# A change to a kernel

A Trainium2 kernel in raw Bass. Each change is traced through the code before it is run; then its result is given, and at the end why.

## The inputs

From the reference program:

~~~python
kernel_name = 'mk_flamingo_gated_d1_seqx_r4_0a0707'
~~~

The reference program's inputs, by name, type and shape:

~~~text
x: float32 [4, 1024, 256]
ctx_768: float32 [4, 154, 192]
mask_BxS2_bk0: bool [4, 154]
g_xattn: float32 [1]
g_ffn: float32 [1]
L0_xattn_W_q: float32 [256, 512]
L0_xattn_W_k: float32 [192, 512]
L0_xattn_W_v: float32 [192, 512]
L0_xattn_W_o: float32 [512, 256]
L0_xattn_b_o: float32 [256]
L0_ffn_gate_w: float32 [32, 256]
L0_ffn_e_bias: float32 [32]
L0_ffn_up_w: float32 [32, 128, 256]
L0_ffn_down_w: float32 [32, 256, 128]
L0_ffn_shared_up_w: float32 [512, 256]
L0_ffn_shared_down_w: float32 [256, 512]
~~~

## The kernel

This version passes the check below. Parts that the changes do not touch are left out, as marked.

~~~python
from contextlib import ExitStack
import concourse.bass as bass
from concourse import mybir
F32 = mybir.dt.float32
BF16 = mybir.dt.bfloat16
I32 = mybir.dt.int32
U32 = mybir.dt.uint32
U8 = mybir.dt.uint8
ALU = mybir.AluOpType
ACT = mybir.ActivationFunctionType
AX_X = mybir.AxisListType.X
P = 128
EPS = 1e-5
BIG = 3.0e38
RSQRT_MAGIC = 1597463007.0
ROUTED_SCALE = 2.5
N_TOK, D = 4096, 256
NB, J = 4, 154
NH, DH, INNER = 8, 64, 512
KC, MC = D // P, INNER // P
NE, NG, GE, TOPG, TOPK = 32, 8, 4, 4, 6
NT = N_TOK // P
TB = 4
NBLK = NT // TB
JP = 160
NCH = NH * JP // P
N_WIN = 8
BANK_H = (3, 2, 3)
BANK_0 = (0, 3, 5)
HALVES = ((0, 4), (1, 5), (2, 6), (3, 7))
REGION = N_TOK + P
N_TILES = 224
N_PAIRS = N_TILES // 2
DUMMY = NE * REGION
WIN = P + J + P
V_SIZE = N_WIN * P
V_AT = NT * D
K_AT = V_AT + NB * V_SIZE
PROB_AT = K_AT + MC * NB * J
Q_AT = PROB_AT + NCH * P
ATT_AT = Q_AT + MC * P
TAIL = NE * 512
RING_BANKS = (0, 1, 2, 3, 4, 5, 7)
FIRST_Q = 11
HEAD_ORDER = ((0, 0), (1, 1), (0, 1), (1, 2), (2, 2), (3, 3), (2, 3), (3, 4), (4, 5), (5, 6), (4, 6), (5, 7), (6, 7),
              (7, 8), (6, 8), (7, 9))
C_EYE, C_IOTA, C_BASE, C_TRI, C_CUM, C_TILE, C_EXP, C_SEG, C_PAD, C_DST = 0, 128, 160, 192, 320, 448, 672, 673, 674, 675
C_ALL = C_DST + TB * TOPK
PAUSE = 320
R_ID, R_W, R_TO, R_BASE, ROW = D, D + TOPK, D + 2 * TOPK, D + 3 * TOPK, D + 3 * TOPK + 2
GAP = 5
DVE_NORM = tuple(t for t in range(10, NT) if t % 4 in (2, 3))
ROW_0 = DUMMY - TOPK * N_TOK
SEG_END = (4, 8, 12, 16, 20, 24, 28, 30, 31, NT)
NSEG = len(SEG_END)
NTAB = -(-NSEG // 4)
TABLES = [(4 * a, min(4, NSEG - 4 * a) * NE) for a in range(NTAB)]
DONE = [-(-((TOPK * P * t + NE * (P - 1)) // P) // 2) for t in SEG_END[:-1]]
PART_LOAD = {DONE[g] + 4 + 3 * i: 4 * g + i for g in range(6) for i in range(4)}
PART_LOAD.update({DONE[6] + 4 + 2 * i: 24 + i for i in range(4)})
STORED = sum(p + 13 < N_PAIRS for p in PART_LOAD)
N_EARLY, N_LAST = len(PART_LOAD), NT - SEG_END[6]
SHARED_STEP = {2 + 5 * i: i for i in range(8 * (NBLK - GAP) - TB)}
def flamingo_block(nc, x, ctx_t, mask, g_xattn, g_ffn, w_q, w_k, w_v, w_o, b_o, gate_t, e_bias,
# ... lines 65 to 67 left out
    rows = nc.dram_tensor("routed_rows", [DUMMY + NE * P + P, ROW], F32, kind="Internal").ap()
    parts = nc.dram_tensor("token_parts", [TOPK * N_TOK + N_TILES * P, D], F32, kind="Internal").ap()
    part_tiles = parts[0:TOPK * N_TOK, :].rearrange("(t p k) d -> t p (k d)", p=P, k=TOPK)
    with ExitStack() as ctx:
        def sb(name, shape, dt):
            return ctx.enter_context(nc.sbuf_tensor(name, shape, dt))
        def sem(name):
            return ctx.enter_context(nc.semaphore(name))
        ps = ctx.enter_context(nc.psum_tensor("ps", [P, 8, 512], F32))
# ... lines 77 to 183 left out
        end_i = sb("end_i", [1, NE], I32)
        flat = hid[:, :, :, :].rearrange("p a s n -> p (a s n)")
        wk, wv, wq, wo = [flat[:, i * 1024:(i + 1) * 1024].rearrange("p (c n) -> p c n", c=n)
                          for i, n in enumerate((2, 2, KC, MC))]
        ctx_w = mid[:, 0:2 * NB * WIN].rearrange("p (c b w) -> p c b w", c=2, b=NB)
        s_x = [sem(f"x_loaded_{i}") for i in range(4)]
        s_wk = sem("key_weights_loaded")
        s_wv = sem("value_weights_loaded")
        s_ctx = [sem(f"context_loaded_{i}") for i in range(2)]
        s_wq = sem("query_output_weights_loaded")
        s_const = sem("constants_loaded")
        s_mrow = sem("mask_row_loaded")
        s_sh = sem("shared_weights_loaded")
        s_we = [sem(f"expert_weights_loaded_{i}") for i in range(3)]
        s_clr = sem("buffers_cleared")
        s_ready = sem("constants_ready")
        s_tanh = sem("tanh_ready")
        s_mask = sem("mask_row_ready")
        s_wos = sem("output_weights_scaled")
        s_xb = sem("output_bias_added")
        s_mp = sem("map_psum")
        s_ma = sem("map_saved_by_act")
        s_mv = sem("map_saved_by_dve")
        s_xn1 = sem("normed_1")
        s_x1p = sem("normed_1_t_psum")
        s_x1t = sem("normed_1_t")
        s_qp = sem("queries_psum")
        s_q = sem("queries")
        s_sc = sem("scores_psum")
        s_half = sem("bank_1_writes_of_row_half")
        s_max = sem("max_ready")
        s_exp = sem("exp_ready")
        s_rs = sem("sum_inverted")
        s_pn = sem("prob_ready")
        s_pnv = sem("prob_ready_by_dve")
        s_ptp = sem("prob_t_psum")
        s_pt = sem("prob_t")
        s_hp = sem("heads_out_t_psum")
        s_at = sem("heads_out_t")
        s_av = sem("attn_out_psum")
        s_x1 = sem("residual_ready")
        s_xn2 = sem("normed_2")
        s_x2p = sem("normed_2_t_psum")
        s_x2t = sem("normed_2_t")
        s_up = sem("shared_hidden_psum")
        s_relu = sem("shared_relu")
        s_h = sem("shared_hidden")
        s_dn = sem("shared_out_psum")
        s_acc = sem("shared_added")
        s_dn2 = sem("late_shared_out_psum")
        s_acc2 = sem("late_shared_added")
        s_lg = sem("logits_psum")
        s_le = sem("logits_exp")
        s_lt = sem("logits_exp_t_psum")
        s_sel = sem("selection_ready")
        s_rk = sem("rank_psum")
        s_rkr = sem("rank_taken")
        s_slot = sem("slots_ready")
        s_sca = [sem(f"rows_scattered_{i}") for i in range(3)]
        s_cnt = sem("counts_psum")
        s_til = sem("tiles_ready")
        s_cum = sem("tiles_cumulated_psum")
        s_pst = sem("tile_compare_ready")
        s_tab = sem("tile_table_psum")
        s_end = sem("expert_ends_ready")
        s_row = sem("tile_table_ready")
        s_zf = sem("padding_cleared")
# ... lines 251 to 267 left out
        def normed_blk(b):
            return norm_sets[b % 3 if b < NBLK - 1 else 3]
        def normed(t):
            return normed_blk(t // TB)[:, t % TB, :]
        block = ctx.enter_context(nc.Block())
        def map_groups():
            for b in range(0, NB, 2):
                for m in range(MC):
                    yield "k", b // 2, m
                for i in range(2):
                    for n in range(2):
                        yield "v", b + i, n
        groups = list(map_groups())
        def saved(eng, g):
            return (g + 2) // 2 if eng == 0 else (g + 1) // 2
        @block.sync
        def _(sp):
# ... lines 285 to 299 left out
            sp.dma_start(w_exp[:, 16:NE, :], w_moe[:, 16:NE, :]).then_inc(s_we[2], 16)
            sp.wait_ge(s_end, 1)
            regs = [[sp.alloc_register(f"sp_row_{i}_{j}") for j in range(4)] for i in range(4)]
            for q in range(NE // 4):
# ... lines 304 to 312 left out
            def load_rows(p):
                if p % 2 == 0:
                    sp.load(regs[p // 2 % 4], row_i[0:1, 2 * p:2 * p + 4])
                if p >= 6:
                    sp.wait_ge(s_xtp, p - 5)
                    sp.wait_ge(s_pick, (p - 6) // 2 + 1)
                for j in range(2):
                    at = sp.snap(regs[p // 2 % 4][p % 2 * 2 + j], min_val=0, max_val=DUMMY + NE * P)
                    sp.dma_start(ring[:, p % 6, j, :], rows[bass.ds(at, P), :]).then_inc(s_ld[p % 6], 16)
            def store(t):
                sp.wait_ge(s_fin, t + 1)
                sp.dma_start(out_tiles[t], x_all[:, t, :]).then_inc(s_st, 16)
# ... lines 325 to 329 left out
            for i in range(N_LAST):
                t = NT - N_LAST + i
                if t in SEG_END:
                    done = DONE[SEG_END.index(t) + 1] if t < SEG_END[-2] else N_PAIRS
                    for j in range(8):
                        sp.wait_ge(s_ys[j], 32 * -(-(done - j) // 8))
# ... lines 336 to 340 left out
        def _(pool):
# ... lines 342 to 354 left out
            def add_bias(t):
                if t % 8 == 0:
                    pool.wait_ge(s_x[t // 8], 16)
                nc.gpsimd.tensor_tensor(x_all[:, t, :], x_in[:, t, :], bias_o[:], ALU.add).then_inc(s_xb, 1)
# ... lines 359 to 361 left out
            def normalise(T):
                pool.wait_ge(s_rs, T + 1)
                p3 = prob[T % 3].rearrange("p (h j) -> p h j", h=NH)[:, :, 0:J]
                nc.gpsimd.tensor_tensor(p3, p3, rsum[:, T % 2, :].unsqueeze(2).broadcast_to([P, NH, J]),
                                        ALU.mult).then_inc(s_pn, 1)
            paused = [0]
            def pause():
                if paused[0]:
                    pool.wait_ge(s_pause, paused[0])
                else:
                    pool.wait_ge(s_xb, NT)
                paused[0] += 1
                nc.gpsimd.memset(bias_o[:].bitcast(BF16)[:, 0:PAUSE], 0.0).then_inc(s_pause, 1)
            def scatter(i):
                t, k = i // TOPK, i % TOPK
                if t % TB == 0 and k == 0:
                    pool.wait_ge(s_slot, t // TB + 1)
                nc.gpsimd.indirect_dma_start(
                    rows, bass.IndirectOffsetOnAxis(ap=slots[:, t, k:k + 1], axis=0), normed(t), None
                ).then_inc(s_sca[t // TB % 3], 16)
                pause()
# ... lines 383 to 398 left out
                for j in range(2):
                    nc.gpsimd.indirect_dma_start(
                        parts, bass.IndirectOffsetOnAxis(ap=place[:, p // 2 % 8, p % 2 * 2 + j:p % 2 * 2 + j + 1], axis=0),
                        y_sb[p % 8][:, j * D:(j + 1) * D], None,
                        bounds_check=bound, oob_is_err=False).then_inc(s_ys[p % 8], 16)
                    pause()
        @block.scalar
        def _(act):
            A = nc.scalar
            for b in range(0, NB, 2):
                for c in range(2):
                    act.dma_start(ctx_w[:, c, b:b + 2, P:P + J],
                                  ctx_t[:, c, b * J:(b + 2) * J].rearrange("p (b j) -> p b j", b=2)).then_inc(s_ctx[b // 2], 16)
            act.dma_start(gates[:, 0:1], g_xattn.partition_broadcast(P)).then_inc(s_const, 16)
            act.dma_start(gates[:, 1:2], g_ffn.partition_broadcast(P)).then_inc(s_const, 16)
            act.dma_start(cst[:], consts).then_inc(s_const, 16)
            act.dma_start(bias_o[:], b_o.partition_broadcast(P)).then_inc(s_const, 16)
            act.dma_start(bias_e[:], e_bias.partition_broadcast(P)).then_inc(s_const, 16)
            act.dma_start(gate_w[:], gate_t).then_inc(s_const, 16)
            act.dma_start(mask_u8, mask.rearrange("b j -> (b j)").partition_broadcast(P)).then_inc(s_mrow, 16)
            act.wait_ge(s_const, 16 * 6)
            A.activation(tanh_g[:], gates[:], ACT.Tanh).then_inc(s_tanh, 1)
            act.drain()
            def save_x1t(T):
                act.wait_ge(s_x1p, T + 1)
                A.activation(x1t[:, :, :].rearrange("p c n -> p (c n)"), ps[:, 6, 0:256], ACT.Copy).then_inc(s_x1t, 1)
            def save_q(T):
                act.wait_ge(s_qp, T + 1)
                A.activation(q_t[:, :, :].rearrange("p m n -> p (m n)"), ps[:, 6, :], ACT.Copy).then_inc(s_q, 1)
            for g, (kind, b, n) in enumerate(groups):
                if g % 2:
                    continue
                bank = RING_BANKS[g % 7]
                act.wait_ge(s_mp, g + 1)
                if g == FIRST_Q + 1:
                    save_x1t(0)
                if g == FIRST_Q + 3:
                    save_q(0)
                if g == 8:
                    act.wait_ge(s_wq, 32)
                    A.activation(wo, wo, ACT.Copy, scale=tanh_g[:, 0:1]).then_inc(s_wos, 1)
                if kind == "k":
                    A.activation(k_all[:, n, 2 * b * J:2 * (b + 1) * J], ps[:, bank, 0:2 * J], ACT.Copy,
                                 scale=DH ** -0.5).then_inc(s_ma, 1)
                else:
                    A.activation(v_all[b][:, 512 * n:512 * n + 512], ps[:, bank, :], ACT.Copy).then_inc(s_ma, 1)
            def exps(T, q):
                act.wait_ge(s_max, 3 * T + q + 1)
                if q == 0 and T >= 3:
                    act.wait_ge(s_ptp, 3 * T - 6)
                for i in range(BANK_H[q]):
                    h = BANK_0[q] + i
                    ins = A.activation(prob[T % 3][:, h * JP:h * JP + J], ps[:, q, i * J:(i + 1) * J], ACT.Exp,
                                       bias=nmax[:, T % 2, h:h + 1], accum_out=esum[:, T % 2, h:h + 1])
                ins.then_inc(s_exp, 1)
            def save_prob_t(T, g):
                act.wait_ge(s_ptp, 3 * T + g + 1)
                if g == 0 and T >= 1:
                    act.wait_ge(s_hp, T)
                n = 256 if g == 2 else 512
                A.activation(prob_t[:, 512 * g:512 * g + n], ps[:, 3 + g % 2, 0:n], ACT.Copy).then_inc(s_pt, 1)
            def save_heads(T):
                act.wait_ge(s_hp, T + 1)
                A.activation(att_t, ps[:, 7, :], ACT.Copy).then_inc(s_at, 1)
            def hidden(i, s):
                act.wait_ge(s_up, 4 * i + s + 1)
                if s == 0 and i >= 2:
                    act.wait_ge(s_dn, 2 * (i - 1))
                h = h_shared[i][:, s, :]
                A.activation(h, ps[:, s, :], ACT.Relu).then_inc(s_relu, 1)
                act.drain()
                A.activation(h, h, ACT.Square).then_inc(s_h, 1)
            def hidden_late(i, s):
                act.wait_ge(s_up, 4 * i + s + 1)
                if s == 0 and i == GAP:
                    act.wait_ge(s_dn, 2 * GAP)
                if s == 0 and i > GAP:
                    act.wait_ge(s_dn2, 4 * (i - GAP))
                h = h_late[:, s, :]
                A.activation(h, ps[:, 4, :], ACT.Relu).then_inc(s_relu, 1)
                act.drain()
                A.activation(h, h, ACT.Square).then_inc(s_h, 1)
            def save_x2t(b, j):
                act.wait_ge(s_x2p, 2 * b + j + 1)
                if b == NBLK - 1:
                    act.wait_ge(s_av, NT)
                A.activation(x2t[b][:, :, 256 * j:256 * j + 256].rearrange("p c (t n) -> p c t n", t=2),
                             ps[:, 5 - j, :].rearrange("p (t c n) -> p c t n", t=2, c=KC), ACT.Copy).then_inc(s_x2t, 1)
            def logits_exp(b):
                act.wait_ge(s_lg, b + 1)
                if b >= 1:
                    act.wait_ge(s_lt, b)
                A.activation(exp_t[:], ps[:, 5, 0:P], ACT.Exp, scale=-1.0).then_inc(s_le, 1)
            for T in range(NT + 3):
                if T >= 3:
                    save_heads(T - 3)
                if T + 1 < NT:
                    save_x1t(T + 1)
                if 2 <= T < NT + 2:
                    save_prob_t(T - 2, 0)
                if T < NT:
                    exps(T, 0)
                if T % 4 == 3 and T >= 7:
                    save_x2t((T - 7) // 4, 0)
                    save_x2t((T - 7) // 4, 1)
                if T < NT:
                    exps(T, 1)
                    exps(T, 2)
                if T + 1 < NT:
                    save_q(T + 1)
                if 2 <= T < NT + 2:
                    save_prob_t(T - 2, 1)
                    save_prob_t(T - 2, 2)
                if T % 4 == 3 and T >= 7:
                    logits_exp((T - 7) // 4)
            act.wait_ge(s_av, NT)
            for i in range(2):
                for s in range(4):
                    hidden(i, s)
            save_x2t(7, 0)
            save_x2t(7, 1)
            logits_exp(7)
            for i in range(2, GAP):
                for s in range(4):
                    hidden(i, s)
            def save_rows_t(p):
                act.wait_ge(s_xtp, p + 1)
                A.activation(xt[:, p % 2, :], ps[:, p % 2, :], ACT.Copy).then_inc(s_xts, 1)
            regs = [[act.alloc_register(f"act_exp_{i}_{j}") for j in range(4)] for i in range(2)]
            def copy_up(p):
                if p == 0:
                    act.wait_ge(s_row, 1)
                    for i in range(3):
                        act.wait_ge(s_we[i], 16)
                if p % 2 == 0:
                    act.load(regs[p // 2 % 2], exp_i[0:1, 2 * p:2 * p + 4])
                for j in range(2):
                    e = act.snap(regs[p // 2 % 2][p % 2 * 2 + j], min_val=0, max_val=NE - 1)
                    ins = A.activation(w_up[p % 2][:, j, :], w_exp[:, bass.ds(e, 1), 0:256].rearrange("p a n -> p (a n)"), ACT.Copy)
                ins.then_inc(s_ewu, 1)
            def save_out(p):
                act.wait_ge(s_edn, p + 1)
                act.wait_ge(s_pick, p // 2 + 1)
                if p >= 8:
                    act.wait_ge(s_ys[p % 8], 32 * (p // 8))
                for j in range(2):
                    ins = A.activation(y_sb[p % 8][:, j * D:(j + 1) * D], ps[:, 6, j * D:(j + 1) * D], ACT.Copy,
                                       scale=pair_w[:, p // 2 % 8, j, 0:1])
                ins.then_inc(s_ey[0], 1)
            def load_parts(t):
                if t in (0, *SEG_END):
                    done = DONE[(0, *SEG_END).index(t)]
                    for i in range(8):
                        act.wait_ge(s_ys[i], 32 * -(-(done - i) // 8))
                if t == 0:
                    act.wait_ge(s_dn, 2 * GAP)
                if t >= 3:
                    act.wait_ge(s_fin, t - 2)
                act.dma_start(parts_sb[t % 3].rearrange("p k d -> p (k d)"), part_tiles[t]).then_inc(s_pl[t % 3], 16)
# ... lines 558 to 574 left out
        def _(dve):
            V = nc.vector
            def newton(var, y, a, half, tmp):
                V.tensor_scalar(a, var, EPS, None, ALU.add)
                V.tensor_scalar(half, var, EPS, -0.5, ALU.add, ALU.mult)
                dve.drain()
                V.tensor_scalar(tmp.bitcast(I32), a.bitcast(I32), 1, None, ALU.logical_shift_right)
                dve.drain()
                V.tensor_scalar(y.bitcast(I32), tmp.bitcast(I32), -1.0, RSQRT_MAGIC, ALU.mult, ALU.add)
                dve.drain()
                for _ in range(3):
                    V.tensor_tensor(a, y, y, ALU.mult)
                    dve.drain()
                    V.tensor_tensor(a, a, half, ALU.mult)
                    dve.drain()
                    V.scalar_tensor_tensor(y, a, 1.5, y, ALU.add, ALU.mult)
                    dve.drain()
            dve.wait_ge(s_const, 16 * 6)
            dve.wait_ge(s_tanh, 1)
            dve.wait_ge(s_mrow, 16)
            V.tensor_scalar(mask_bf[:].rearrange("p b j -> p (b j)"), mask_u8, -1.0, BIG / DH, ALU.add, ALU.mult).then_inc(s_mask, 1)
            V.tensor_copy(tri_bf[:], cst[:, C_TRI:C_TRI + P])
            V.tensor_scalar(bias_o[:], bias_o[:], tanh_g[:, 0:1], None, ALU.mult)
            dve.wait_ge(s_clr, 1)
            V.memset(pad_row[:, R_BASE:R_BASE + 1], 1.0).then_inc(s_ready, 1)
            def stats(t):
                dve.wait_ge(s_x[t // 8], 16)
                for i in range(2):
                    V.bn_stats(st1[:, t % 4 + i, :], x_in[:, t + i, :])
                dve.drain()
                for i in range(2):
                    V.bn_aggr(mv1[:, t + i, :], st1[:, t % 4 + i, :])
            def norm_in_scale(a, b):
                dve.drain()
                n = slice(a, b)
                newton(mv1[:, n, 1], rstd1[:, n], nwt[:, 0, n], nwt[:, 1, n], nwt[:, 2, n])
            def norm_in(T):
                if T >= 2:
                    dve.wait_ge(s_x1p, T - 1)
                V.tensor_scalar(x_n1[:, T % 2, :], x_in[:, T, :], mv1[:, T, 0:1], rstd1[:, T:T + 1],
                                ALU.subtract, ALU.mult).then_inc(s_xn1, 1)
            for g, (kind, b, n) in enumerate(groups):
                if g % 2 == 0:
                    continue
                bank = RING_BANKS[g % 7]
                dve.wait_ge(s_mp, g + 1)
                if kind == "k":
                    V.tensor_scalar(k_all[:, n, 2 * b * J:2 * (b + 1) * J], ps[:, bank, 0:2 * J], DH ** -0.5, None,
                                    ALU.mult).then_inc(s_mv, 1)
                else:
                    V.tensor_copy(v_all[b][:, 512 * n:512 * n + 512], ps[:, bank, :]).then_inc(s_mv, 1)
                if g == 3:
                    stats(0)
                    stats(2)
                    norm_in_scale(0, 4)
                    norm_in(0)
                    norm_in(1)
                if g == 11:
                    stats(4)
                    stats(6)
                    norm_in_scale(4, 8)
            def maxima(T, q):
                dve.wait_ge(s_sc, 3 * T + q + 1)
                h, n = BANK_0[q], BANK_H[q]
                V.tensor_reduce(nmax[:, T % 2, h:h + n], ps[:, q, 0:n * J].rearrange("p (a j) -> p a j", a=n),
                                op=ALU.max, axis=AX_X, negate=True).then_inc(s_max, 1)
            def invert(T):
                dve.wait_ge(s_exp, 3 * T + 3)
                V.reciprocal(rsum[:, T % 2, :], esum[:, T % 2, :]).then_inc(s_rs, 1)
            def normalise(T):
                p3 = prob[T % 3].rearrange("p (h j) -> p h j", h=NH)[:, :, 0:J]
                V.tensor_tensor(p3, p3, rsum[:, T % 2, :].unsqueeze(2).broadcast_to([P, NH, J]), ALU.mult).then_inc(s_pnv, 1)
            def residual(T):
                dve.wait_ge(s_av, T + 1)
                dve.wait_ge(s_xb, T + 1)
                V.tensor_tensor(x_all[:, T, :], ps[:, 7, 0:D], x_all[:, T, :], ALU.add).then_inc(s_x1, 1)
                dve.drain()
                V.bn_stats(st2[:], x_all[:, T, :])
                dve.drain()
                V.bn_aggr(mv2[:, T % (2 * TB), :], st2[:])
            def norm_out(b):
                mv, y = mv2[:, b % 2 * TB:(b % 2 + 1) * TB, :], rstd2[:]
                a, half, tmp = [nwt[:, i, 0:TB] for i in range(3)]
                r, w = normed_blk(max(b - 1, 0)), weight[:]
                dve.drain()
                V.tensor_scalar(a, mv[:, :, 1], EPS, None, ALU.add)
                V.tensor_scalar(half, mv[:, :, 1], EPS, -0.5, ALU.add, ALU.mult)
# ... lines 662 to 671 left out
                if b >= 1:
                    V.tensor_scalar(total[:], total[:], 1e-20, None, ALU.add)
                dve.drain()
                V.tensor_tensor(a, y, y, ALU.mult)
                if b >= 1:
                    V.reciprocal(total[:], total[:])
                dve.drain()
                V.tensor_tensor(a, a, half, ALU.mult)
                if b >= 1:
                    V.tensor_scalar(total[:], total[:], tanh_g[:, 1:2], ROUTED_SCALE, ALU.mult, ALU.mult)
                dve.drain()
                V.scalar_tensor_tensor(y, a, 1.5, y, ALU.add, ALU.mult)
                if b >= 1:
                    V.tensor_tensor(r[:, :, R_W:R_W + TOPK], w, total[:].unsqueeze(2).broadcast_to([P, TB, TOPK]),
                                    ALU.mult).then_inc(s_slot, 1)
                dve.drain()
                for _ in range(2):
                    V.tensor_tensor(a, y, y, ALU.mult)
                    dve.drain()
                    V.tensor_tensor(a, a, half, ALU.mult)
                    dve.drain()
                    V.scalar_tensor_tensor(y, a, 1.5, y, ALU.add, ALU.mult)
                    dve.drain()
                if 3 <= b < NBLK - 1:
                    dve.wait_ge(s_x2p, 2 * (b - 2))
                    dve.wait_ge(s_sca[b % 3], 16 * 24 * (b // 3))
                for i in range(TB):
                    T = TB * b + i
                    V.tensor_scalar(normed(T)[:, 0:D], x_all[:, T, :], mv[:, i, 0:1], rstd2[:, i:i + 1],
                                    ALU.subtract, ALU.mult).then_inc(s_xn2, 1)
            def add_shared(i, h):
                dve.wait_ge(s_dn, 2 * i + h + 1)
                x2 = x_all[:, TB * i + 2 * h:TB * i + 2 * h + 2, :].rearrange("p t d -> p (t d)")
                V.scalar_tensor_tensor(x2, ps[:, 6 + h, :], tanh_g[:, 1:2], x2, ALU.mult, ALU.add).then_inc(s_acc, 1)
            def add_late(t):
                dve.wait_ge(s_dn2, t - TB * GAP + 1)
                V.scalar_tensor_tensor(x_all[:, t, :], ps[:, 5, t % 2 * D:(t % 2 + 1) * D], tanh_g[:, 1:2], x_all[:, t, :],
                                       ALU.mult, ALU.add).then_inc(s_acc2, 1)
            first, other, low, chosen = [grp[:, i, :, :] for i in range(4)]
            def router_groups(b):
                dve.wait_ge(s_lt, b + 1)
                V.tensor_scalar(score[:].rearrange("p t e -> p (t e)"), ps[:, 5, 0:P], 1.0, None, ALU.add)
                dve.drain()
                V.reciprocal(score[:], score[:])
                dve.drain()
                V.tensor_tensor(biased[:], score[:], bias_e[:].unsqueeze(1).broadcast_to([P, TB, NE]), ALU.add)
                dve.drain()
                V.tensor_tensor(mx[:], biased[:, :, 0:NE:2], biased[:, :, 1:NE:2], ALU.max)
                V.tensor_tensor(mn[:], biased[:, :, 0:NE:2], biased[:, :, 1:NE:2], ALU.min)
# ... lines 721 to 840 left out
            dve.wait_ge(s_cnt, 1)
            V.scalar_tensor_tensor(end_i[:], ps[0:1, 4, 32:32 + NE], -1.0, base_e[0:1, :], ALU.add, ALU.add).then_inc(s_end, 1)
            V.tensor_scalar(tiles_i, ps[:, 4, 0:4 * NTAB], float(P - 1), None, ALU.add)
            dve.drain()
# ... lines 845 to 891 left out
            def relu_square(p):
                dve.wait_ge(s_eup, p + 1)
                h, r = ps[:, 2 + p % 2, 0:256], relu[p % 2]
                V.tensor_scalar(r, h, 0.0, None, ALU.max)
                dve.drain()
                V.scalar_tensor_tensor(h_t[:, p % 2, :], h, 0.0, r, ALU.max, ALU.mult).then_inc(s_eht, 1)
            def save_out(p):
                dve.wait_ge(s_edn, p + 1)
                if p >= 8:
                    dve.wait_ge(s_ys[p % 8], 32 * (p // 8))
                w = pair_w[:, p // 2 % 8, 2:4, 0]
                V.tensor_tensor(y_sb[p % 8].rearrange("p (j d) -> p j d", j=2),
                                ps[:, 7, :].rearrange("p (j d) -> p j d", j=2),
                                w.unsqueeze(2).broadcast_to([P, 2, D]), ALU.mult).then_inc(s_ey[1], 1)
            def add_parts(t, step):
                g = parts_sb[t % 3]
                if step == 0:
                    dve.wait_ge(s_pl[t % 3], 16 * (t // 3 + 1))
                    V.tensor_tensor(g[:, 0:3, :], g[:, 0:3, :], g[:, 3:6, :], ALU.add)
                elif step == 1:
                    V.tensor_tensor(g[:, 0, :], g[:, 0, :], g[:, 1, :], ALU.add)
                    V.tensor_tensor(x_all[:, t, :], x_all[:, t, :], g[:, 2, :], ALU.add)
                else:
                    V.tensor_tensor(x_all[:, t, :], x_all[:, t, :], g[:, 0, :], ALU.add).then_inc(s_fin, 1)
            pick_rows(0)
# ... lines 917 to 935 left out
                add_late(t)
            dve.drain()
            for t in range(NT - N_LAST, NT):
                g = sums[:, t - NT + N_LAST, :, :]
                dve.wait_ge(s_pl2[t - NT + N_LAST], 16)
                V.tensor_tensor(g[:, 0, :], g[:, 0, :], g[:, 1, :], ALU.add)
                dve.drain()
                V.tensor_tensor(x_all[:, t, :], x_all[:, t, :], g[:, 0, :], ALU.add)
                dve.drain()
                dve.wait_ge(s_pp, t - NT + N_LAST + 1)
                V.tensor_tensor(x_all[:, t, :], ps[:, t % 4, 0:D], x_all[:, t, :], ALU.add).then_inc(s_fin, 1)
        @block.tensor
        def _(pe):
            M = nc.tensor.matmul
            pe.wait_ge(s_clr, 1)
            pe.wait_ge(s_wk, 16)
            def normed_1_t(T):
                pe.wait_ge(s_xn1, T + 1)
                if T == 0:
                    pe.wait_ge(s_ready, 1)
                else:
                    pe.wait_ge(s_q, T)
                for c in range(KC):
                    ins = nc.tensor.transpose(ps[:, 6, c * P:(c + 1) * P], x_n1[:, T % 2, c * P:(c + 1) * P], ident)
                ins.then_inc(s_x1p, 1)
            def queries(T):
                pe.wait_ge(s_x1t, T + 1)
                for m in range(MC):
                    for c in range(KC):
                        ins = M(ps[:, 6, m * P:(m + 1) * P], wq[:, c, m * P:(m + 1) * P], x1t[:, c, :],
                                start=c == 0, stop=c == KC - 1, skip_group_check=True)
                ins.then_inc(s_qp, 1)
            for g, (kind, b, n) in enumerate(groups):
                bank = RING_BANKS[g % 7]
                if g >= 7:
                    pe.wait_ge((s_ma, s_mv)[(g - 7) % 2], saved((g - 7) % 2, g - 7))
                if kind == "k":
                    if n == 0:
                        pe.wait_ge(s_ctx[b], 32)
                    for c in range(2):
                        ins = M(ps[:, bank, 0:2 * J], wk[:, c, n * P:(n + 1) * P], ctx_w[:, c, 2 * b:2 * b + 2, P:P + J],
                                start=c == 0, stop=c == 1)
                else:
                    if b == 0 and n == 0:
                        pe.wait_ge(s_wv, 16)
                    for w in range(4 * n, 4 * n + 4):
                        h, ch = w // 2, (w + 1) // 2
                        win = P + ch * P - h * JP
                        for c in range(2):
                            ins = M(ps[:, bank, w % 4 * P:(w % 4 + 1) * P], ctx_w[:, c, b, win:win + P],
                                    wv[:, c, :].rearrange("p (g n) -> p g n", g=2)[:, :, h * DH:(h + 1) * DH],
                                    start=c == 0, stop=c == 1, skip_group_check=True)
                ins.then_inc(s_mp, 1)
                if g == FIRST_Q:
                    normed_1_t(0)
                if g == FIRST_Q + 2:
                    pe.wait_ge(s_wq, 32)
                    queries(0)
            normed_1_t(1)
            pe.wait_ge(s_ma, saved(0, len(groups) - 1))
            pe.wait_ge(s_mv, saved(1, len(groups) - 1))
            pe.wait_ge(s_mask, 1)
            def bank_free(T, q):
                if T >= 1:
                    pe.wait_ge(s_exp, 3 * T - 2 + q)
            def mask_row(b, q):
                r = slice(DH, 2 * DH) if q == 2 else slice(0, DH)
                return M(ps[:, q, 0:BANK_H[q] * J].rearrange("p (h j) -> p h j", j=J), ones_bf[r, :],
                         mask_bf[r, b:b + 1, :].broadcast_to([DH, BANK_H[q], J]), start=True, stop=False,
                         skip_group_check=True)
            def head(b, m, half):
                h = HALVES[m][half]
                q = 0 if h < BANK_0[1] else 1 if h < BANK_0[2] else 2
                r = slice(half * DH, (half + 1) * DH)
                at = (h - BANK_0[q]) * J
                return M(ps[:, q, at:at + J], q_t[r, m, :], k_all[r, m, b * J:(b + 1) * J], start=False, stop=True,
                         skip_group_check=True)
            def scores(T):
                b = T // (NT // NB)
                pe.wait_ge(s_q, T + 1)
                bank_free(T, 1)
                mask_row(b, 1).then_inc(s_half, 1)
                bank_free(T, 2)
                mask_row(b, 2)
                mask_row(b, 0)
                head(b, 0, 0)
                pe.wait_ge(s_half, 2 * T + 1)
                head(b, 0, 1).then_inc(s_half, 1)
                head(b, 1, 0)
                head(b, 1, 1)
                head(b, 2, 0).then_inc(s_sc, 1)
                head(b, 2, 1)
                pe.wait_ge(s_half, 2 * T + 2)
                head(b, 3, 0).then_inc(s_sc, 1)
                head(b, 3, 1).then_inc(s_sc, 1)
            def probs_t(T, g):
                if g == 0:
                    early = len([t for t in DVE_NORM if t <= T])
                    if T in DVE_NORM:
                        pe.wait_ge(s_pnv, early)
                    else:
                        pe.wait_ge(s_pn, T + 1 - early)
                    if T >= 1:
                        pe.wait_ge(s_pt, 3 * T)
                elif g == 1:
                    if T >= 5:
                        pe.wait_ge(s_x2t, 2 * ((T - 1) // TB))
                else:
                    pe.wait_ge(s_pt, 3 * T + 1)
                for c in range(4 * g, min(4 * g + 4, NCH)):
                    ins = nc.tensor.transpose(ps[:, (3, 4, 3)[g], c % 4 * P:(c % 4 + 1) * P],
                                              prob[T % 3][:, c * P:(c + 1) * P], ident)
                ins.then_inc(s_ptp, 1)
            def heads_out(T):
                b = T // (NT // NB)
                if T >= 1:
                    pe.wait_ge(s_x1, T)
                for i, (h, c) in enumerate(HEAD_ORDER):
                    if i in (0, 7, 13):
                        pe.wait_ge(s_pt, 3 * T + (0, 7, 13).index(i) + 1)
                    at = (h % 4 + c % 5) * P + h // 4 * DH
                    ins = M(ps[h % 2 * DH:(h % 2 + 1) * DH, 7, h // 2 * P:(h // 2 + 1) * P], v_all[b][:, at:at + DH],
                            prob_t[:, c * P:(c + 1) * P], start=c * P <= h * JP, stop=(c + 1) * P >= h * JP + J,
                            skip_group_check=True)
                ins.then_inc(s_hp, 1)
            def attn_out(T):
                pe.wait_ge(s_at, T + 1)
                if T == 0:
                    pe.wait_ge(s_wos, 1)
                for m in range(MC):
                    ins = M(ps[:, 7, 0:D], att_t[:, m * P:(m + 1) * P], wo[:, m, :], start=m == 0, stop=m == MC - 1,
                            skip_group_check=True)
                ins.then_inc(s_av, 1)
            def normed_2_t(b, j):
                pe.wait_ge(s_xn2, TB * b + 2 * j + 2)
                if j == 1:
                    pe.wait_ge(s_pt, 3 * min(TB * b + 5, NT))
                elif b >= 1:
                    pe.wait_ge(s_rkr, b)
                for i in range(2):
                    T = TB * b + 2 * j + i
                    for c in range(KC):
                        ins = nc.tensor.transpose(ps[:, 5 - j, i * 256 + c * P:i * 256 + (c + 1) * P],
                                                  normed(T)[:, c * P:(c + 1) * P], ident)
                ins.then_inc(s_x2p, 1)
            def logits(b):
                pe.wait_ge(s_x2t, 2 * b + 2)
                for c in range(KC):
                    for i in range(TB):
                        ins = M(ps[i * NE:(i + 1) * NE, 5, 0:P], gate_w[:, c, :], x2t[b][:, c, i * P:(i + 1) * P],
                                start=c == 0, stop=c == KC - 1, skip_group_check=True)
                ins.then_inc(s_lg, 1)
            def logits_t(b):
                pe.wait_ge(s_le, b + 1)
                nc.tensor.transpose(ps[:, 5, 0:P], exp_t[:], ident).then_inc(s_lt, 1)
            def ranks(b):
                pe.wait_ge(s_sel, b + 1)
                if b >= 1:
                    pe.wait_ge(s_slot, b)
                o = ps[:, 5, 0:P].rearrange("p (t e) -> p t e", t=TB)
                M(o, tri_bf[:], sel[:], start=True, stop=False, skip_group_check=True)
                M(o, ones_bf[:], live.unsqueeze(1).broadcast_to([P, TB, NE]), start=False, stop=False, skip_group_check=True)
                for i in range(TB - 1):
                    ins = M(o[:, i + 1:TB, :], ones_bf[:], sel[:, i:i + 1, :].broadcast_to([P, TB - 1 - i, NE]),
                            start=False, stop=i == TB - 2, skip_group_check=True)
                ins.then_inc(s_rk, 1)
            def up(i, s):
                if i == 0 and s == 0:
                    pe.wait_ge(s_sh, 16)
# ... lines 1105 to 1114 left out
            def down(i, h):
                if h == 0:
                    pe.wait_ge(s_h, 4 * i + 4)
                if i == 0:
                    pe.wait_ge((s_q, s_x1)[h], NT)
                else:
                    pe.wait_ge(s_acc, 2 * i - 1 + h)
                for t in (2 * h, 2 * h + 1):
                    for s in range(4):
                        ins = M(ps[:, 6 + h, t % 2 * D:(t % 2 + 1) * D], h_shared[i][:, s, t * P:(t + 1) * P], down_sh[:, s, :],
                                start=s == 0, stop=s == 3, skip_group_check=True)
                ins.then_inc(s_dn, 1)
            def up_late(i, s):
                if s == 0:
                    pe.wait_ge(s_x2t, 2 * i + 2)
                pe.wait_ge(s_relu, 4 * i + s)
                for c in range(KC):
                    ins = M(ps[:, 4, :], up_sh[:, c, s, :], x2t[i][:, c, :], start=c == 0, stop=c == KC - 1)
                ins.then_inc(s_up, 1)
            def down_late(t):
                if t % TB == 0:
                    pe.wait_ge(s_h, t + TB)
                if t > TB * GAP:
                    pe.wait_ge(s_acc2, t - TB * GAP)
                for s in range(4):
                    ins = M(ps[:, 5, t % 2 * D:(t % 2 + 1) * D], h_late[:, s, t % TB * P:(t % TB + 1) * P], down_sh[:, s, :],
                            start=s == 0, stop=s == 3, skip_group_check=True)
                ins.then_inc(s_dn2, 1)
            for T in range(NT + 3):
                if T < NT:
                    scores(T)
                elif T == NT + 1:
                    for s in range(3):
                        up(0, s)
                elif T == NT + 2:
                    up(0, 3)
                if 2 <= T < NT + 2:
                    probs_t(T - 2, 0)
                if T % 4 == 1 and T >= 9:
                    ranks((T - 9) // 4)
                if T % 4 == 3 and T >= 7:
                    normed_2_t((T - 7) // 4, 0)
                    normed_2_t((T - 7) // 4, 1)
                if T >= 3:
                    attn_out(T - 3)
                if T + 1 < NT:
                    queries(T + 1)
                if 2 <= T < NT + 2:
                    probs_t(T - 2, 1)
                    probs_t(T - 2, 2)
                if T % 4 == 3 and T >= 7:
                    logits((T - 7) // 4)
                if 2 <= T < NT + 2:
                    heads_out(T - 2)
                if T % 4 == 3 and T >= 7:
                    logits_t((T - 7) // 4)
                if T + 2 < NT:
                    normed_1_t(T + 2)
            for s in range(4):
                up(1, s)
            down(0, 0)
            normed_2_t(7, 0)
            normed_2_t(7, 1)
            down(0, 1)
            logits(7)
            up(2, 0)
            logits_t(7)
            up(2, 1)
            up(2, 2)
            up(2, 3)
            down(1, 0)
            ranks(7)
            down(1, 1)
            pe.wait_ge(s_slot, NBLK)
            for a, (s, n) in enumerate(TABLES):
# ... lines 1190 to 1223 left out
            def rows_t(p):
                pe.wait_ge(s_ld[p % 6], 32 * (p // 6 + 1))
                if p == 0:
                    pe.wait_ge(s_relu, 4 * GAP)
                for j in range(2):
                    for c in range(KC):
                        ins = nc.tensor.transpose(ps[:, p % 2, j * 256 + c * P:j * 256 + (c + 1) * P],
                                                  ring[:, p % 6, j, c * P:(c + 1) * P], ident)
                ins.then_inc(s_xtp, 1)
            def expert(p, j):
                return pe.snap(regs[p // 2 % 2][p % 2 * 2 + j], min_val=0, max_val=NE - 1)
            def expert_up(p):
                pe.wait_ge(s_xts, p + 1)
                pe.wait_ge(s_ewu, p + 1)
                for j in range(2):
                    for c in range(KC):
                        ins = M(ps[:, 2 + p % 2, j * P:(j + 1) * P], w_up[p % 2][:, j, c * P:(c + 1) * P],
                                xt[:, p % 2, j * 256 + c * P:j * 256 + (c + 1) * P],
                                start=c == 0, stop=c == KC - 1, skip_group_check=True)
                ins.then_inc(s_eup, 1)
# ... lines 1244 to 1259 left out
            for p in range(N_PAIRS + 1):
# ... lines 1261 to 1266 left out
                if p in SHARED_STEP:
                    i, s = GAP + SHARED_STEP[p] // 8, SHARED_STEP[p] % 8
                    if s < 4:
                        up_late(i, s)
                    else:
                        down_late(TB * i + s - 4)
            for t in range(NT - TB, NT):
# ... lines 1274 to 1279 left out
_INS = ["x", "ctx_t", "mask", "g_xattn", "g_ffn", "w_q", "w_k", "w_v", "w_o", "b_o", "gate_t", "e_bias",
        "w_sh", "w_moe", "consts"]
def kernel(x, ctx_768, mask_BxS2_bk0, g_xattn, g_ffn, L0_xattn_W_q, L0_xattn_W_k, L0_xattn_W_v, L0_xattn_W_o,
# ... lines 1283 to 1290 left out
    def by_rows(a, chunks):
        a = np.asarray(a, f32)
        full = np.zeros((chunks * P, a.shape[1]), f32)
        full[:a.shape[0]] = a
        return full.reshape(chunks, P, -1).transpose(1, 0, 2)
    def by_halves(a):
        a = np.asarray(a, f32)
        return a.reshape(a.shape[0], NH, DH)[:, [h for pair in HALVES for h in pair], :].reshape(a.shape[0], -1)
    up, down = np.asarray(L0_ffn_up_w), np.asarray(L0_ffn_down_w)
    ups = up.transpose(2, 0, 1).reshape(KC, P, NE, P).transpose(1, 2, 0, 3).reshape(P, NE, 2 * P)
# ... lines 1301 to 1329 left out
    for name in _INS:
        a = np.ascontiguousarray(arrays[name])
        feeds[f"in_{name}"] = a
        args.append(nc.dram_tensor(f"in_{name}", a.shape, mybir.dt.from_np(a.dtype), kind="ExternalInput").ap())
    out = nc.dram_tensor("out", arrays["x"].shape, F32, kind="ExternalOutput").ap()
# ... lines 1335 to 1338 left out
~~~

## The check

Each version is built for the chip and then run in the instruction-level simulator with its race detector on. The run must end, and the outputs must be finite and agree with the reference within bounds. A version can fail by a data race, a semaphore race, a deadlock, NaN or inf, wrong values, a read of memory that it has not written, or a refusal by the build. The simulator fills memory that was never written with NaN and refuses most reads of bytes that still belong to an earlier tile.

## Change 1, to the kernel above

~~~diff
--- before.py
+++ after.py
@@ -205,20 +205,19 @@
         s_ma = sem("map_saved_by_act")
         s_mv = sem("map_saved_by_dve")
         s_xn1 = sem("normed_1")
-        s_x1p = sem("normed_1_t_psum")
+        s_end = sem("heads_out_and_normed_1_t_psum")
         s_x1t = sem("normed_1_t")
         s_qp = sem("queries_psum")
         s_q = sem("queries")
         s_sc = sem("scores_psum")
-        s_half = sem("bank_1_writes_of_row_half")
+        s_half = sem("bank_1_writes_of_upper_rows")
         s_max = sem("max_ready")
         s_exp = sem("exp_ready")
         s_rs = sem("sum_inverted")
         s_pn = sem("prob_ready")
         s_pnv = sem("prob_ready_by_dve")
-        s_ptp = sem("prob_t_psum")
+        s_ptp = sem("prob_t_first_and_rest_psum")
         s_pt = sem("prob_t")
-        s_hp = sem("heads_out_t_psum")
         s_at = sem("heads_out_t")
         s_av = sem("attn_out_psum")
         s_x1 = sem("residual_ready")
@@ -420,7 +419,7 @@
             A.activation(tanh_g[:], gates[:], ACT.Tanh).then_inc(s_tanh, 1)
             act.drain()
             def save_x1t(T):
-                act.wait_ge(s_x1p, T + 1)
+                act.wait_ge(s_end, T + 1)
                 A.activation(x1t[:, :, :].rearrange("p c n -> p (c n)"), ps[:, 6, 0:256], ACT.Copy).then_inc(s_x1t, 1)
             def save_q(T):
                 act.wait_ge(s_qp, T + 1)
@@ -445,20 +444,21 @@
             def exps(T, q):
                 act.wait_ge(s_max, 3 * T + q + 1)
                 if q == 0 and T >= 3:
-                    act.wait_ge(s_ptp, 3 * T - 6)
+                    act.wait_ge(s_ptp, 2 * T - 4)
                 for i in range(BANK_H[q]):
                     h = BANK_0[q] + i
                     ins = A.activation(prob[T % 3][:, h * JP:h * JP + J], ps[:, q, i * J:(i + 1) * J], ACT.Exp,
                                        bias=nmax[:, T % 2, h:h + 1], accum_out=esum[:, T % 2, h:h + 1])
                 ins.then_inc(s_exp, 1)
             def save_prob_t(T, g):
-                act.wait_ge(s_ptp, 3 * T + g + 1)
+                if g <= 1:
+                    act.wait_ge(s_ptp, 2 * T + g + 1)
                 if g == 0 and T >= 1:
-                    act.wait_ge(s_hp, T)
+                    act.wait_ge(s_end, T + 4)
                 n = 256 if g == 2 else 512
                 A.activation(prob_t[:, 512 * g:512 * g + n], ps[:, 3 + g % 2, 0:n], ACT.Copy).then_inc(s_pt, 1)
             def save_heads(T):
-                act.wait_ge(s_hp, T + 1)
+                act.wait_ge(s_end, T + 5)
                 A.activation(att_t, ps[:, 7, :], ACT.Copy).then_inc(s_at, 1)
             def hidden(i, s):
                 act.wait_ge(s_up, 4 * i + s + 1)
@@ -479,7 +479,7 @@
                 act.drain()
                 A.activation(h, h, ACT.Square).then_inc(s_h, 1)
             def save_x2t(b, j):
-                act.wait_ge(s_x2p, 2 * b + j + 1)
+                act.wait_ge(s_x2p, b + 1)
                 if b == NBLK - 1:
                     act.wait_ge(s_av, NT)
                 A.activation(x2t[b][:, :, 256 * j:256 * j + 256].rearrange("p c (t n) -> p c t n", t=2),
@@ -504,11 +504,11 @@
                 if T < NT:
                     exps(T, 1)
                     exps(T, 2)
-                if T + 1 < NT:
-                    save_q(T + 1)
                 if 2 <= T < NT + 2:
                     save_prob_t(T - 2, 1)
                     save_prob_t(T - 2, 2)
+                if T + 1 < NT:
+                    save_q(T + 1)
                 if T % 4 == 3 and T >= 7:
                     logits_exp((T - 7) // 4)
             act.wait_ge(s_av, NT)
@@ -610,7 +610,7 @@
                 newton(mv1[:, n, 1], rstd1[:, n], nwt[:, 0, n], nwt[:, 1, n], nwt[:, 2, n])
             def norm_in(T):
                 if T >= 2:
-                    dve.wait_ge(s_x1p, T - 1)
+                    dve.wait_ge(s_end, T - 1)
                 V.tensor_scalar(x_n1[:, T % 2, :], x_in[:, T, :], mv1[:, T, 0:1], rstd1[:, T:T + 1],
                                 ALU.subtract, ALU.mult).then_inc(s_xn1, 1)
             for g, (kind, b, n) in enumerate(groups):
@@ -634,7 +634,8 @@
                     stats(6)
                     norm_in_scale(4, 8)
             def maxima(T, q):
-                dve.wait_ge(s_sc, 3 * T + q + 1)
+                if q == 0:
+                    dve.wait_ge(s_sc, T + 1)
                 h, n = BANK_0[q], BANK_H[q]
                 V.tensor_reduce(nmax[:, T % 2, h:h + n], ps[:, q, 0:n * J].rearrange("p (a j) -> p a j", a=n),
                                 op=ALU.max, axis=AX_X, negate=True).then_inc(s_max, 1)
@@ -693,7 +694,7 @@
                     V.scalar_tensor_tensor(y, a, 1.5, y, ALU.add, ALU.mult)
                     dve.drain()
                 if 3 <= b < NBLK - 1:
-                    dve.wait_ge(s_x2p, 2 * (b - 2))
+                    dve.wait_ge(s_x2p, b - 2)
                     dve.wait_ge(s_sca[b % 3], 16 * 24 * (b // 3))
                 for i in range(TB):
                     T = TB * b + i
@@ -957,7 +958,7 @@
                     pe.wait_ge(s_q, T)
                 for c in range(KC):
                     ins = nc.tensor.transpose(ps[:, 6, c * P:(c + 1) * P], x_n1[:, T % 2, c * P:(c + 1) * P], ident)
-                ins.then_inc(s_x1p, 1)
+                ins.then_inc(s_end, 1)
             def queries(T):
                 pe.wait_ge(s_x1t, T + 1)
                 for m in range(MC):
@@ -999,7 +1000,7 @@
                 if T >= 1:
                     pe.wait_ge(s_exp, 3 * T - 2 + q)
             def mask_row(b, q):
-                r = slice(DH, 2 * DH) if q == 2 else slice(0, DH)
+                r = slice(0, DH) if q == 0 else slice(DH, 2 * DH)
                 return M(ps[:, q, 0:BANK_H[q] * J].rearrange("p (h j) -> p h j", j=J), ones_bf[r, :],
                          mask_bf[r, b:b + 1, :].broadcast_to([DH, BANK_H[q], J]), start=True, stop=False,
                          skip_group_check=True)
@@ -1014,20 +1015,18 @@
                 b = T // (NT // NB)
                 pe.wait_ge(s_q, T + 1)
                 bank_free(T, 1)
-                mask_row(b, 1).then_inc(s_half, 1)
+                mask_row(b, 1)
                 bank_free(T, 2)
+                mask_row(b, 0)
                 mask_row(b, 2)
-                mask_row(b, 0)
                 head(b, 0, 0)
-                pe.wait_ge(s_half, 2 * T + 1)
                 head(b, 0, 1).then_inc(s_half, 1)
-                head(b, 1, 0)
-                head(b, 1, 1)
-                head(b, 2, 0).then_inc(s_sc, 1)
-                head(b, 2, 1)
-                pe.wait_ge(s_half, 2 * T + 2)
+                for m in (1, 2):
+                    head(b, m, 0)
+                    head(b, m, 1)
+                head(b, 3, 1)
+                pe.wait_ge(s_half, T + 1)
                 head(b, 3, 0).then_inc(s_sc, 1)
-                head(b, 3, 1).then_inc(s_sc, 1)
             def probs_t(T, g):
                 if g == 0:
                     early = len([t for t in DVE_NORM if t <= T])
@@ -1045,7 +1044,8 @@
                 for c in range(4 * g, min(4 * g + 4, NCH)):
                     ins = nc.tensor.transpose(ps[:, (3, 4, 3)[g], c % 4 * P:(c % 4 + 1) * P],
                                               prob[T % 3][:, c * P:(c + 1) * P], ident)
-                ins.then_inc(s_ptp, 1)
+                if g != 1:
+                    ins.then_inc(s_ptp, 1)
             def heads_out(T):
                 b = T // (NT // NB)
                 if T >= 1:
@@ -1057,7 +1057,8 @@
                     ins = M(ps[h % 2 * DH:(h % 2 + 1) * DH, 7, h // 2 * P:(h // 2 + 1) * P], v_all[b][:, at:at + DH],
                             prob_t[:, c * P:(c + 1) * P], start=c * P <= h * JP, stop=(c + 1) * P >= h * JP + J,
                             skip_group_check=True)
-                ins.then_inc(s_hp, 1)
+                if T + 4 >= NT:
+                    ins.then_inc(s_end, 1)
             def attn_out(T):
                 pe.wait_ge(s_at, T + 1)
                 if T == 0:
@@ -1077,7 +1078,8 @@
                     for c in range(KC):
                         ins = nc.tensor.transpose(ps[:, 5 - j, i * 256 + c * P:i * 256 + (c + 1) * P],
                                                   normed(T)[:, c * P:(c + 1) * P], ident)
-                ins.then_inc(s_x2p, 1)
+                if j == 1:
+                    ins.then_inc(s_x2p, 1)
             def logits(b):
                 pe.wait_ge(s_x2t, 2 * b + 2)
                 for c in range(KC):
@@ -1157,11 +1159,11 @@
                     normed_2_t((T - 7) // 4, 1)
                 if T >= 3:
                     attn_out(T - 3)
-                if T + 1 < NT:
-                    queries(T + 1)
                 if 2 <= T < NT + 2:
                     probs_t(T - 2, 1)
                     probs_t(T - 2, 2)
+                if T + 1 < NT:
+                    queries(T + 1)
                 if T % 4 == 3 and T >= 7:
                     logits((T - 7) // 4)
                 if 2 <= T < NT + 2:
~~~

### Trace

1. The diff, in its order.
 - Names: `s_x1p` and `s_hp` go, and `s_end = sem("heads_out_and_normed_1_t_psum")` comes. `s_half` and `s_ptp` keep their names.
 - `save_x1t` waits on `s_end`.
 - `exps`, `save_prob_t` and `save_heads` get new counts on `s_ptp` and `s_end` (prob, prob_t, banks 3, 4, 7).
 - `save_x2t` waits for `s_x2p` at b + 1 (banks 4, 5).
 - ACT moves `save_q` behind the prob_t copies (bank 6).
 - DVE: `norm_in` waits on `s_end`, `maxima` waits once per T, `norm_out` waits for b - 2.
 - PE: `normed_1_t` increments `s_end`. `mask_row` and `scores` change row halves, order and increments (banks 0 to 2).
 - PE: `probs_t`, `heads_out` and `normed_2_t` increment less often, and `queries` moves behind `probs_t(…, 2)`.

2. Row halves in `scores`. Bank 1 holds heads 3 and 4. Head 4 is `(0, 1)`, upper rows, and head 3 is `(3, 0)`, lower rows. The mask of bank 1 now uses upper rows, the same row tile as head 4, which follows it and increments `s_half`. Head 3 waits for `s_half` T + 1: 1 at T = 0, 17 at T = 16, 32 at T = 31. Bank 0 has heads 0 to 2, all lower, with a lower mask. Bank 2 has heads 5 to 7, all upper, with an upper mask. The Trainium skill's page on TensorE says different row tiles may overlap while matmuls still complete in program order. Bank 1 is the only bank with two row tiles, and its wait separates them.

3. Is one `s_sc` enough for three banks? The increment sits on `head(b, 3, 0)`, the last matmul. Completion in program order covers head 7 in bank 2 and the banks before. DVE waits T + 1 at q = 0, and its later q values follow on the same queue. The next writes are held by `bank_free`: `s_exp` 3T - 1 for bank 1, then 3T before the masks of banks 0 and 2. At T = 1 that is 2 and 3, which are the exps of q = 1 and q = 2. Ordered.

4. `s_ptp` now counts g = 0 and g = 2. After T it is 2T + 2. `exps(3, 0)` waits for 2, all transposes of T = 0; `exps(31, 0)` waits for 58, those of T = 28. `save_prob_t(T, 1)` waits for 2T + 2, so g = 1 and g = 2 are both done, and g = 2 needs only `s_pt` 3T + 1 from the g = 0 copy. No cycle arises, and the g = 2 copy comes behind on the same ACT queue.

5. Moving `queries` and `save_q`: in trip T = 5, PE does `probs_t(3, 1)`, `probs_t(3, 2)`, `queries(6)`. ACT does `save_prob_t(3, 0)`, the exps, `save_prob_t(3, 1)`, `(3, 2)`, `save_q(6)`. The g = 0 copy precedes both, so both queues advance. `normed_1_t(7)` still waits for `s_q` 7 before it overwrites bank 6.

6. `s_x2p` counts once per block. `save_x2t(b, 0)` waits for b + 1, given by the j = 1 transposes. Those wait for `s_pt` 3(4b + 5), which at b = 0 is 15, finished by ACT's trip T = 6, before its trip 7. `norm_out(3)` waits for 1, the transposes of block 0. Part of `norm_out` is left out; the printed wait agrees.

7. Counts intended for `s_end`. `normed_1_t(T)` brings it to T + 1. `heads_out(T)` is followed in the same PE trip by `normed_1_t(T + 4)`, giving T + 5, up to T = 27 (32). For T = 28 to 31 `heads_out` increments itself: 33 to 36. `save_heads(0)` waits for 5, `save_heads(27)` for 32, `save_heads(31)` for 36. `save_prob_t(1, 0)` waits for 5, which implies `heads_out(0)`. The PE-side arithmetic holds.

8. Who else owns this name? The context of the list still contains, further down, `s_end = sem("expert_ends_ready")`. Python binds the name a second time, before any engine block is traced. The first semaphore is left unused, and every `s_end` means the second. That one already has an increment on DVE, `V.scalar_tensor_tensor(end_i[:], …).then_inc(s_end, 1)`, and a wait on SP, `sp.wait_ge(s_end, 1)`.

9. Are the PE, ACT and DVE waits disturbed by the shared use? The DVE increment comes after `dve.wait_ge(s_cnt, 1)`. The count matmuls need all routing blocks, and printed PE code places `pe.wait_ge(s_slot, NBLK)` after the T loop. By then PE has issued 36 increments, so DVE makes it 37. No ACT threshold is borrowed by DVE, and the increments are ordered. A semaphore race is therefore not the clearest description; the SP wait is simply met by the wrong event.

10. What does SP do after its wait? Originally value 1 meant that `end_i` was written. Now `normed_1_t(0)`, issued after group 11 of the map phase, supplies 1. SP passes about as soon as its earlier loads are issued, and goes on to `for q in range(NE // 4)`. The body at lines 304 to 312 is left out, but `end_i` is [1, NE] int32, its producer is tied to this wait, and the registers allocated come in fours. That loop is where the 32 ends would be loaded for the padding clears. The sole printed writer of `end_i` is the DVE instruction after `s_cnt`, dozens of trips after `normed_1_t(0)`.

11. Could SP be late enough by another wait? Lines 285 to 299 are left out, yet nothing printed before `sp.wait_ge(s_end, 1)` depends on the counts: only the load of `w_exp[:, 16:NE, :]` is visible. Nor does DVE wait for SP before writing `end_i`. SP therefore reads bytes never written and uses them as row offsets into `rows`. The fill pattern taken as an int32 is no valid row. The same pair is also an unordered read and write of `end_i`, but the read comes first in time by a wide margin.

12. Weighing. The reordered scores, the merged counts and the moved copies hold. The double binding of `s_end` lets SP through after one PE transpose group. The forecast is an early read of unwritten `end_i`, or an out-of-range offset from it. A data race report on `end_i` is the second possibility, and a semaphore complaint about PE and DVE both feeding `s_end` the third.

Verdict before the run: it reads memory that it has not written, or goes out of bounds (chance of passing: 3 in 100).

### Result

The version read memory that it had not written, or went out of bounds.

~~~text
RuntimeError: Attempt to read data for sbuf tensor end_i (id: 69) accessed memory that's uninitialized
~~~

## Trying a fix

Step 8 found the double binding, and step 10 its effect: `sp.wait_ge(s_end, 1)` is met by `normed_1_t(0)`, so `end_i` is read uninitialized, as the message says. The repair separates the names. Renaming the merged PE semaphore keeps any left-out use of `s_end` on the expert ends.

~~~diff
--- before.py
+++ after.py
@@ -206,5 +206,5 @@
         s_mv = sem("map_saved_by_dve")
         s_xn1 = sem("normed_1")
-        s_end = sem("heads_out_and_normed_1_t_psum")
+        s_x1p = sem("heads_out_and_normed_1_t_psum")
         s_x1t = sem("normed_1_t")
         s_qp = sem("queries_psum")
@@ -420,5 +420,5 @@
             act.drain()
             def save_x1t(T):
-                act.wait_ge(s_end, T + 1)
+                act.wait_ge(s_x1p, T + 1)
                 A.activation(x1t[:, :, :].rearrange("p c n -> p (c n)"), ps[:, 6, 0:256], ACT.Copy).then_inc(s_x1t, 1)
             def save_q(T):
@@ -455,9 +455,9 @@
                     act.wait_ge(s_ptp, 2 * T + g + 1)
                 if g == 0 and T >= 1:
-                    act.wait_ge(s_end, T + 4)
+                    act.wait_ge(s_x1p, T + 4)
                 n = 256 if g == 2 else 512
                 A.activation(prob_t[:, 512 * g:512 * g + n], ps[:, 3 + g % 2, 0:n], ACT.Copy).then_inc(s_pt, 1)
             def save_heads(T):
-                act.wait_ge(s_end, T + 5)
+                act.wait_ge(s_x1p, T + 5)
                 A.activation(att_t, ps[:, 7, :], ACT.Copy).then_inc(s_at, 1)
             def hidden(i, s):
@@ -611,5 +611,5 @@
             def norm_in(T):
                 if T >= 2:
-                    dve.wait_ge(s_end, T - 1)
+                    dve.wait_ge(s_x1p, T - 1)
                 V.tensor_scalar(x_n1[:, T % 2, :], x_in[:, T, :], mv1[:, T, 0:1], rstd1[:, T:T + 1],
                                 ALU.subtract, ALU.mult).then_inc(s_xn1, 1)
@@ -959,5 +959,5 @@
                 for c in range(KC):
                     ins = nc.tensor.transpose(ps[:, 6, c * P:(c + 1) * P], x_n1[:, T % 2, c * P:(c + 1) * P], ident)
-                ins.then_inc(s_end, 1)
+                ins.then_inc(s_x1p, 1)
             def queries(T):
                 pe.wait_ge(s_x1t, T + 1)
@@ -1059,5 +1059,5 @@
                             skip_group_check=True)
                 if T + 4 >= NT:
-                    ins.then_inc(s_end, 1)
+                    ins.then_inc(s_x1p, 1)
             def attn_out(T):
                 pe.wait_ge(s_at, T + 1)
~~~

`s_end` again has only the DVE write of `end_i` as its printed producer, so SP waits for that write. `s_x1p` takes all 36 PE increments; the thresholds T + 1, T + 4, T + 5 and T - 1 stay within them. No semaphore is added. The remaining risk is a second fault that the early read hid: one `s_sc` increment covering both row tiles, or a left-out wait on a merged count. Both look unlikely. Chance of passing: 88 in 100.

The patched version passed the check.

The patched version passed, which confirms that the shared name was the fault and that no second one lay behind it in the simulator; it was not run on a chip. The patch cures the fault: SP again waits for the DVE write. It adds no wait and gives up no part of the change. The seven edits ran together, so none is proven alone. Giving the expert-ends semaphore another name at its definition, its DVE increment and its SP wait would, by the printed lines, separate the two as well.

## Why change 1 failed

The deciding rule comes from the code: a threshold of 1 means "`end_i` written" only while no other increment of the semaphore can come before that of the DVE instruction that writes it. Before the change, `s_x1p` and `s_hp` were names of their own, so no printed PE increment reached `s_end`.

A chip would be harmed: the wait would pass early there too, and the load behind it, likely SP's, would take whatever bytes `end_i` held in place of the expert ends.

The trace in hindsight. The forecast was right. Step 8 decided it by finding the second binding of `s_end`; steps 10 and 11 followed SP's wait to the premature read. Steps 7 and 9 count rightly: 32 increments from `normed_1_t` and 4 from `heads_out` make 36. Steps 10 and 11 rested on left-out lines for the SP load and the use of its values as row offsets. The result settles that `end_i` was read unwritten; the offset going out of bounds was not reached. The patched version, which keeps the reordered scores and merged counts, bears out what steps 2 to 7 conclude, for the simulator only. One formula in step 6 is too wide: `min(TB * b + 5, NT)` caps the `s_pt` threshold, so block 7 waits for 96, not for 3(4b + 5) = 99.

To carry over. When a change introduces or renames a semaphore variable, search the whole list of definitions for a later assignment to the same Python name. Then list every increment and every wait that the final binding receives, above all waits with a threshold as low as 1.
